# A change to a kernel

A Trainium2 kernel in raw Bass for eight cores. Each change is traced through the code before it is run; then its result is given, and at the end why.

## The inputs

From the reference program:

~~~python
kernel_name = 'mk_recurrent_d1_jaxref_1024_2796e7'
def setup_inputs(seed: int = 0):
    np.random.seed(seed)
    _w = jnp.asarray
    def _L0_attn_setup():
        import jax, jax.numpy as jnp
        import numpy as np
        PALACE_N = 64
        PALACE_BLOCK = 8
        def _palace_base():
            pid = jnp.arange(PALACE_N) // PALACE_BLOCK
            intra = pid[:, None] == pid[None, :]
            return jnp.where(intra, 1.0, 0.5).astype(jnp.float32)
        def _get_mask(T, inter_palace_weight):
            base = _palace_base()
            ii = jnp.arange(T) % PALACE_N
            base_T = base[ii[:, None], ii[None, :]]
            intra = (base_T == 1.0).astype(jnp.float32)
            inter = (base_T < 1.0).astype(jnp.float32)
            return intra + jax.nn.sigmoid(inter_palace_weight) * inter
        key = jax.random.key(seed)
        ks = jax.random.split(key, 5)
        B, T, D = (4, 2048, 1024)
        x = jax.random.normal(ks[0], (B, T, D), dtype=jnp.float32)
        s = 1.0 / np.sqrt(D)
        Wq = jax.random.normal(ks[1], (D, D), dtype=jnp.float32) * s
        Wk = jax.random.normal(ks[2], (D, D), dtype=jnp.float32) * s
        Wv = jax.random.normal(ks[3], (D, D), dtype=jnp.float32) * s
        inter_palace_weight = jnp.float32(0.1)
        return {'x': x, 'Wq': Wq, 'Wk': Wk, 'Wv': Wv, 'inter_palace_weight': inter_palace_weight}
    _L0_attn_in = _L0_attn_setup()
    def _L0_ffn_setup():
        import jax, jax.numpy as jnp
        import numpy as np
        EPS = 1e-05
        def _quantize(W):
            gamma = jnp.mean(jnp.abs(W))
            return jnp.clip(jnp.round(W / (gamma + EPS)), -1.0, 1.0)
        key = jax.random.key(seed)
        k_x, k_w1, k_b1, k_w2, k_b2 = jax.random.split(key, 5)
        n_embd = 1024
        d_ff = 4 * n_embd
        B, S = (4, 4096)
        bound1 = 1.0 / np.sqrt(n_embd)
        bound2 = 1.0 / np.sqrt(d_ff)
        x = jax.random.normal(k_x, (B, S, n_embd), dtype=jnp.float32)
        W1 = jax.random.uniform(k_w1, (d_ff, n_embd), jnp.float32, -bound1, bound1)
        b1 = jax.random.uniform(k_b1, (d_ff,), jnp.float32, -bound1, bound1)
        W2 = jax.random.uniform(k_w2, (n_embd, d_ff), jnp.float32, -bound2, bound2)
        b2 = jax.random.uniform(k_b2, (n_embd,), jnp.float32, -bound2, bound2)
        return {'x': x, 'W1': W1, 'b1': b1, 'W2': W2, 'b2': b2}
    _L0_ffn_in = _L0_ffn_setup()
    _d = {
        "L0_attn_x": _L0_attn_in["x"],
        "L0_attn_Wq": _L0_attn_in["Wq"],
        "L0_attn_Wk": _L0_attn_in["Wk"],
        "L0_attn_Wv": _L0_attn_in["Wv"],
        "L0_attn_inter_palace_weight": _L0_attn_in["inter_palace_weight"],
        "L0_ffn_W1": _L0_ffn_in["W1"],
        "L0_ffn_b1": _L0_ffn_in["b1"],
        "L0_ffn_W2": _L0_ffn_in["W2"],
        "L0_ffn_b2": _L0_ffn_in["b2"],
    }
    _x0 = _d["L0_attn_x"]
    _d["L0_attn_x"] = jax.random.normal(jax.random.fold_in(jax.random.key(seed), 1), (8, 2048, 1024), dtype=_x0.dtype)
    del _x0
    return _d
~~~

## The kernel

This version passes the check below. Parts that the changes do not touch are left out, as marked.

~~~python
import contextlib
import numpy as np
import concourse.bass as bass
import concourse.mybir as mybir
from concourse.bass_utils import run_bass_kernel_spmd
F32 = mybir.dt.float32
BF16 = mybir.dt.bfloat16
AF = mybir.ActivationFunctionType
ALU = mybir.AluOpType
AX = mybir.AxisListType
T, D, F = 2048, 1024, 4096
H, HD = 16, 64
HP = H // 2
DC = D // 128
KC = T // 128
TS = T // 512
NQ = 4
FCQ = F // NQ // 128
NITP = HP * TS
NGR = NITP * KC // 2
# ... lines 21 to 31 stand in the diff
PRE = [("K", 0, 0), ("Q", 0), ("K", 0, 1), ("K", 0, 2), ("K", 0, 3)]
FFN = []
for _q in range(NQ):
# ... lines 35 to 48 stand in the diff
        slot[THR_SLOT[k]] = ("THR", k)
    free = [g for g in range(NGR) if slot[g] is None]
    vs = [("V", tc) for tc in range(KC)]
    fs = list(FFN)
    for g in free:
        if vs:
            slot[g] = vs.pop(0)
        elif g >= FFN_FROM:
            slot[g] = fs.pop(0)
    return slot, fs
SLOT, TAIL = build_slots()
UNITS = PRE + [u for u in SLOT if u is not None] + TAIL
NPRE = len(PRE)
# ... lines 62 to 68 stand in the diff
for _u in UNITS:
    _n[_u in ON_ACT] += 1
    EV_AT[_u] = _n[_u in ON_ACT]
GAM_AT = {}
for _i in range(NGAM):
# ... lines 74 to 93 stand in the diff
assert len(STAGE) == 2 * NGAM + NQZ
def perm_for(t):
    pid = (np.arange(t) % 64) // 8
    return np.argsort(pid, kind="stable")
def build_nc():
    nc = bass.Bass("TRN2", target_bir_lowering=False)
    xP = nc.dram_tensor("xP", [T, D], F32, kind="ExternalInput").ap()
    xT = nc.dram_tensor("xT", [D, T], F32, kind="ExternalInput").ap()
    wqd = nc.dram_tensor("wqb", [HP * 128, DC * 128], F32, kind="ExternalInput").ap()
    wkd = nc.dram_tensor("wkb", [HP * 128, DC * 128], F32, kind="ExternalInput").ap()
    wvd = nc.dram_tensor("wvb", [2 * 128, DC * 512], F32, kind="ExternalInput").ap()
    w1d = nc.dram_tensor("w1b", [F, D], F32, kind="ExternalInput").ap()
    w2d = nc.dram_tensor("w2b", [F, D], F32, kind="ExternalInput").ap()
    b1d = nc.dram_tensor("b1r", [128, F // 128], F32, kind="ExternalInput").ap()
    b2d = nc.dram_tensor("b2r", [128, DC], F32, kind="ExternalInput").ap()
    ipwd = nc.dram_tensor("ipw", [128, 1], F32, kind="ExternalInput").ap()
    idd = nc.dram_tensor("ident", [128, 128], BF16, kind="ExternalInput").ap()
    outT = nc.dram_tensor("outT", [D, T], F32, kind="ExternalOutput").ap()
    arena = nc.alloc_sbuf_tensor("arena", [128, ARENA], mybir.dt.uint8).ap()
    def at(off, cols, dtype):
        return arena[0:128, off:off + cols * (2 if dtype == BF16 else 4)].bitcast(dtype)
    vt = at(2 * T, HP * KC * 128, BF16)
    s_of = [at(2 * T * p, T, BF16) for p in range(HP)]
    o = 2 * T + 2 * HP * KC * 128
    o_xn = o
    xn = at(o, DC * T, BF16)
    o += 2 * DC * T
    o_att = o
    qb = [at(o + 2048 * i, 1024, BF16) for i in range(2)]
    o += 4096
    kb = [at(o + 2 * T * i, T, BF16) for i in range(2)]
    o += 4 * T
    pt = [at(o + 2048 * i, 1024, BF16) for i in range(PR)]
# ... lines 127 to 132 stand in the diff
    un = [at(o + 1024 * i, 512, BF16) for i in range(2)]
    lnd = at(o + 2048, 512, F32)
    rcp = at(o + 4096, 512, BF16)
    o += 5120
    o_xr = o_att + 2048 * (ER + 4)
    xr = [at(o_xr + 2048 * i if i < 8 else o_xn + 2048 * (i - 8), 512, F32) for i in range(RR)]
    assert o_xr + 2048 * 8 <= o
    ot = [at(o_att + 2048 * i, 512, F32) for i in range(ER)]
    cb = [at(o_att + 2048 * (ER + i), 512, F32) for i in range(3)]
    gb = [at(o_att + 2048 * (ER + 3) + 1024 * i, 512, BF16) for i in range(2)]
    assert o_att + 2048 * (ER + 4) <= o
    o_y = o
    y = at(o, DC * T, BF16)
    o += 2 * DC * T
    o_h = o
    h = at(o, FCQ * T, BF16)
    o += 2 * FCQ * T
    gam = [at(o_y + 8192 * i, 2048, F32) for i in range(GR)]
    wv = [at(o_h + 20480, DC * 512, BF16), at(o_y + 8192 * GR, DC * 512, BF16)]
    xs = [at(o_h + 4096 * i, 1024, F32) for i in range(XR)]
    xh = [at(o_h + 16384 + 2048 * i, 1024, BF16) for i in range(2)]
    stg = [at(o + 4096 * i, 1024, F32) for i in range(SR)]
    o += 4096 * SR
    wz = [at(o + 2048 * i, 1024, BF16) for i in range(QR)]
    o += 2048 * QR
    lt = at(o, 1024, BF16)
    o += 2048
    ident = at(o, 128, BF16)
# ... lines 161 to 163 left out
    b2r = at(o, DC, F32)
# ... lines 165 to 167 left out
    gsum = [at(o + 32 * i, 1, F32) for i in range(2)]
# ... lines 169 to 171 left out
    onesf = at(o, 128, F32)
# ... lines 173 to 181 left out
    ones32 = at(o, 32, BF16)
    o += 64
    assert o <= ARENA, o
    PS = nc.alloc_psum_tensor("PS", [128, 4096], F32).ap()
    PSh = PS.bitcast(BF16)
    def bank(i):
        return PS[:, 512 * i:512 * (i + 1)]
    def v_heads(half, kc):
# ... lines 190 to 202 stand in the diff
    d_id, d_b1, d_b2, d_ipw = sem("d_id"), sem("d_b1"), sem("d_b2"), sem("d_ipw")
    d_x = [sem(f"d_x{i}") for i in range(XR)]
    d_wv = [sem(f"d_wv{i}") for i in range(2)]
    d_wq, d_wk = sem("d_wq"), sem("d_wk")
    d_gam = [sem(f"d_gam{i}") for i in range(GR)]
    d_stg = [sem(f"d_stg{i}") for i in range(SR)]
    d_xr = [sem(f"d_xr{i}") for i in range(RR)]
    d_out = [sem(f"d_out{i}") for i in range(ER)]
# ... lines 211 to 218 stand in the diff
    def wait_out_of_psum(e, units):
        on_v = [EV_AT[u] for u in units if u not in ON_ACT]
        on_a = [EV_AT[u] for u in units if u in ON_ACT]
        if on_v:
# ... lines 223 to 228 stand in the diff
                e.wait_ge(v_xh, tc - XR + 1)
            e.dma_start(out=xs[tc % XR][:], in_=xP[tc * 128:(tc + 1) * 128, :]).then_inc(d_x[tc % XR], 16)
            if tc == 0:
                e.dma_start(out=ident[:], in_=idd[:]).then_inc(d_id, 16)
            if tc == XR - 1:
                e.dma_start(out=ipwt[:], in_=ipwd[:]).then_inc(d_ipw, 16)
                e.dma_start(out=b1r[:], in_=b1d[:]).then_inc(d_b1, 16)
                e.dma_start(out=b2r[:], in_=b2d[:]).then_inc(d_b2, 16)
        for kind, i in STAGE:
            if kind == "gam":
                src = (w1d if i < NGAM else w2d)[256 * (i % NGAM):256 * (i % NGAM + 1), :]
                if i >= GR:
                    e.wait_ge(v_gam, i - GR + 1)
                e.dma_start(out=gam[i % GR][:], in_=src.rearrange("(b p) n -> p b n", p=128)
                            ).then_inc(d_gam[i % GR], 16)
            else:
                qi, j = i // 16, i % 16
                row = (qi * 8 + j % 8) * 128
                if i >= SR:
                    e.wait_ge(v_qz, i - SR + 1)
                e.dma_start(out=stg[i % SR][:], in_=(w1d if j < 8 else w2d)[row:row + 128, :]
                            ).then_inc(d_stg[i % SR], 16)
    def gpsimd_program(e):
        e.wait_ge(d_x[0], 16)
        e.dma_start(out=wv[0][:], in_=wvd[0:128, :]).then_inc(d_wv[0], 16)
        e.dma_start(out=wk[:], in_=wkd[0:128, :]).then_inc(d_wk, 16)
        e.dma_start(out=wq[:], in_=wqd[0:128, :]).then_inc(d_wq, 16)
        e.wait_ge(v_xh, KC - 4)
        e.dma_start(out=wv[1][:], in_=wvd[128:256, :]).then_inc(d_wv[1], 16)
        for hp in range(1, HP):
            e.wait_ge(p_u, U_OF[("K", hp - 1, TS - 1)] + 1)
            e.dma_start(out=wk[:], in_=wkd[hp * 128:(hp + 1) * 128, :]).then_inc(d_wk, 16)
            e.wait_ge(p_u, U_OF[("Q", hp * TS - 1)] + 1)
            e.dma_start(out=wq[:], in_=wqd[hp * 128:(hp + 1) * 128, :]).then_inc(d_wq, 16)
        e.wait_ge(v_s, NITP)
        for i, u in enumerate(LASTF2):
            dc, ts = u[2], u[3]
            if i == ER:
                e.wait_ge(p_u, U_OF[("F1", NQ - 1, FCQ - 1, TS - 1)] + 1)
            if i >= RR:
                e.wait_ge(v_o, i - RR + 1)
# ... lines 270 to 337 stand in the diff
                e.wait_ge(a_xn, tc - 1)
            for c in range(DC):
                mm = e.transpose(PSh[:, 1024 * (tc % 2) + 128 * c:1024 * (tc % 2) + 128 * (c + 1)],
                                 xh[tc % 2][:, c * 128:(c + 1) * 128], ident[:])
            mm.then_inc(p_tr, 1)
        def v_first(tc):
            e.wait_ge(a_xn, tc + 1)
            if tc >= 2:
                e.wait_ge(a_v, tc - 1)
            for c in range(DC):
                mm = e.matmul(bank(2 + tc % 2), xn[:, c * T + tc * 128:c * T + (tc + 1) * 128],
                              wv[0][:, c * 512:(c + 1) * 512], start=(c == 0), stop=(c == DC - 1))
            mm.then_inc(p_v, 1)
        e.wait_ge(d_id, 16)
        for tc in range(KC):
            transposes(tc)
            if tc == 1:
                e.wait_ge(d_wv[0], 16)
            if tc >= 1:
                v_first(tc - 1)
            if tc >= 4 and tc % 4 == 0:
                unit(("K", 0, tc // 4 - 1))
                if tc == 4:
# ... lines 361 to 403 stand in the diff
                    mm = e.matmul(bank(4)[32 * q:32 * q + 32, :], vt[:, col:col + 32],
# ... lines 405 to 446 stand in the diff
            e.wait_ge(p_tr, tc + 1)
            e.activation(out=xn.rearrange("p (c t) -> p c t", c=DC)[:, :, tc * 128:(tc + 1) * 128],
                         in_=PSh[:, 1024 * (tc % 2):1024 * (tc % 2 + 1)].rearrange("p (c t) -> p c t", c=DC),
                         func=AF.Copy).then_inc(a_xn, 1)
        def to_vt(tc):
            e.wait_ge(p_v, tc + 1)
            e.activation(out=v_heads(0, tc), in_=bank(2 + tc % 2).rearrange("p (h c) -> p h c", h=4),
                         func=AF.Copy).then_inc(a_v, 1)
        e.wait_ge(v_c, 1)
        for tc in range(KC):
# ... lines 457 to 470 left out
        to_xn(KC - 1)
        to_vt(KC - 2)
        to_vt(KC - 1)
        def exps(gi):
            b = 1024 * (gi % 2)
            e.wait_ge(p_s, gi + 1)
            if gi >= PR:
# ... lines 478 to 484 stand in the diff
                         scale=0.125, bias=-4.0).then_inc(a_exp, 1)
        def ln_den(itp):
            e.wait_ge(v_d, itp + 1)
            e.activation(out=lnd[0:64, :], in_=lnd[0:64, :], func=AF.Ln).then_inc(a_ln, 1)
        def recip(itp, hh):
            e.wait_ge(a_ln, itp + 1)
            if itp >= 1:
# ... lines 492 to 504 stand in the diff
        def send(n):
            dc, ts = LASTF2[n][2], LASTF2[n][3]
            e.wait_ge(v_o, n + 1)
            e.dma_start(out=outT[dc * 128:(dc + 1) * 128, ts * 512:(ts + 1) * 512],
                        in_=ot[n % ER][:]).then_inc(d_out[n % ER], 16)
        e.wait_ge(d_b1, 16)
        for u in TAIL:
# ... lines 512 to 518 stand in the diff
                e.wait_ge(p_u, U_OF[u] + 1)
                if n >= 2:
# ... lines 521 to 527 stand in the diff
            send(n)
        for i in range(ER):
            e.wait_ge(d_out[i], 16 * (len(LASTF2) // ER))
    def vector_program(e):
        e.memset(epsT[:], 1e-5).then_inc(v_c, 1)
        e.memset(ones32[:], 1.0).then_inc(v_c, 1)
        e.memset(onesf[:], 1.0).then_inc(v_c, 1)
# ... lines 535 to 542 left out
            e.bn_aggr(out=bmv[tc % 2][:], in_=bst[tc % 2][:]).then_inc(v_mv, 1)
        def normalise(tc):
            e.wait_ge(a_rs, tc + 1)
            e.wait_ge(v_mv, tc + 1)
            if tc >= 2:
                e.wait_ge(p_tr, tc - 1)
            e.tensor_scalar(out=xh[tc % 2][:], in0=xs[tc % XR][:], scalar1=bmv[tc % 2][:, 0:1],
# ... lines 550 to 556 stand in the diff
                if hp >= 2:
                    e.wait_ge(p_s, (hp - 1) * TS * KC)
                e.tensor_copy(out=kb[hp % 2][:, ts * 512:(ts + 1) * 512], in_=src).then_inc(v_u, 1)
            elif u[0] == "Q":
                itp = u[1]
                if itp == 0:
                    e.wait_ge(v_sg, 2)
                if itp >= 2:
                    e.wait_ge(p_s, (itp - 1) * KC)
                e.tensor_single_scalar(out=qb[itp % 2][:, 256:768], in_=src, scalar=sig[:, 0:1], op=ALU.mult)
                e.tensor_copy(out=qb[itp % 2].rearrange("p (a c) -> p a c", a=4)[:, 0:4:3, :],
                              in_=src.rearrange("p (a c) -> p a c", a=2)).then_inc(v_u, 1)
            elif u[0] == "V":
                e.tensor_copy(out=v_heads(1, u[1]), in_=src.rearrange("p (h c) -> p h c", h=4)).then_inc(v_u, 1)
            elif u[0] == "THR":
                k = u[1]
                e.tensor_scalar(out=thr[k][:], in0=src[:, 0:1], scalar1=0.5 / (D * F), scalar2=0.5e-5,
                                op0=ALU.mult, op1=ALU.add).then_inc(v_u, 1)
                e.wait_ge(v_u, EV_AT[u])
                e.tensor_single_scalar(out=thrn[k][:], in_=thr[k][:], scalar=-1.0, op=ALU.mult).then_inc(v_thr, 1)
            elif u[0] == "F1":
                qi, fc, ts = u[1], u[2], u[3]
                if F_OF[u] == 0:
                    e.wait_ge(d_b1, 16)
                e.tensor_scalar(out=h[:, fc * T + ts * 512:fc * T + (ts + 1) * 512], in0=src,
                                scalar1=b1r[:, qi * FCQ + fc:qi * FCQ + fc + 1], scalar2=0.0,
                                op0=ALU.add, op1=ALU.max).then_inc(v_u, 1)
            else:
                qi, dc, ts = u[1], u[2], u[3]
                yt = y[:, dc * T + ts * 512:dc * T + (ts + 1) * 512]
                if qi == 0:
                    if (dc, ts) == (0, 0):
                        e.wait_ge(d_b2, 16)
                    e.tensor_single_scalar(out=yt, in_=src, scalar=b2r[:, dc:dc + 1], op=ALU.add).then_inc(v_u, 1)
                else:
                    e.wait_ge(v_u, EV_AT[("F2", qi - 1, dc, ts)])
                    e.tensor_tensor(out=yt, in0=yt, in1=src, op=ALU.add).then_inc(v_u, 1)
        def absolute_sum(i):
            e.wait_ge(d_gam[i % GR], 16 * (i // GR + 1))
            e.tensor_reduce(out=gred[:, i:i + 1], in_=gam[i % GR][:], axis=AX.X, op=ALU.add,
                            apply_absolute_value=True).then_inc(v_gam, 1)
            if i % NGAM == NGAM - 1:
                k = i // NGAM
                e.wait_ge(v_gam, i + 1)
                e.tensor_reduce(out=gsum[k][:], in_=gred[:, k * NGAM:(k + 1) * NGAM], axis=AX.X,
                                op=ALU.add).then_inc(v_gs, 1)
        def quantise(n):
            k = n // 8 % 2
            e.wait_ge(v_thr, k + 1)
            e.wait_ge(d_stg[n % SR], 16 * (n // SR + 1))
            if n >= 1:
                e.wait_ge(v_qz, n)
            e.tensor_single_scalar(out=lt[:], in_=stg[n % SR][:], scalar=thrn[k][:, 0:1],
                                   op=ALU.is_lt).then_inc(v_lt, 1)
            e.wait_ge(v_lt, n + 1)
            if n >= QR:
# ... lines 613 to 638 stand in the diff
            for hh in range(2):
# ... lines 640 to 646 stand in the diff
            dc, ts = LASTF2[n][2], LASTF2[n][3]
            e.wait_ge(a_u, EV_AT[LASTF2[n]])
            if n == 0:
                e.wait_ge(v_s, NITP)
            if n >= 3:
                e.wait_ge(v_o, n - 2)
            e.tensor_tensor(out=cb[n % 3][:], in0=gb[n % 2][:], in1=s_of[dc][:, ts * 512:(ts + 1) * 512],
                            op=ALU.mult).then_inc(v_cb, 1)
        def result(n):
# ... lines 656 to 659 left out
            e.tensor_tensor(out=ot[n % ER][:], in0=cb[n % 3][:], in1=xr[n % RR][:], op=ALU.add).then_inc(v_o, 1)
        stats(0)
        for tc in range(KC):
            if tc + 1 < KC:
                stats(tc + 1)
            normalise(tc)
            if tc == XR + 1:
                e.wait_ge(a_sg, 1)
                e.tensor_single_scalar(out=sgp[:], in_=sge[:], scalar=1.0, op=ALU.add).then_inc(v_sg, 1)
                e.wait_ge(v_sg, 1)
                e.reciprocal(out=sig[:], in_=sgp[:]).then_inc(v_sg, 1)
            if tc >= 6 and tc % 4 == 2:
                out_of_psum(("K", 0, tc // 4 - 1))
# ... lines 673 to 692 stand in the diff
                quantise(0)
            if THR_EV.get(g - 2) == 0:
# ... lines 695 to 704 stand in the diff
            elif u[0] == "F2":
                n = LASTF2.index(u)
                product(n)
                if n >= 1:
                    result(n - 1)
            if quant_after(F_OF[u]) is not None:
                quantise(quant_after(F_OF[u]))
# ... lines 712 to 720 left out
def _blocks(wT, rows, cols):
    k, n = wT.shape[0] // rows, wT.shape[1] // cols
    return np.ascontiguousarray(wT.reshape(k, rows, n, cols).transpose(2, 1, 0, 3)).reshape(n * rows, k * cols)
def _prep_inputs(x, Wq, Wk, Wv, ipw, W1, b1, W2, b2):
    import ml_dtypes
    perm = perm_for(T)
    wqb = _blocks(np.asarray(Wq, dtype=np.float32).T, 128, 128)
    wkb = _blocks(np.asarray(Wk, dtype=np.float32).T, 128, 128)
    wvb = _blocks(np.asarray(Wv, dtype=np.float32).T, 128, 512)
    w1b = _blocks(np.asarray(W1, dtype=np.float32).T, 128, 128)
    w2T = np.asarray(W2, dtype=np.float32).T
    w2b = np.concatenate([_blocks(w2T[q * (F // NQ):(q + 1) * (F // NQ)], 128, 128) for q in range(NQ)])
    b1r = np.ascontiguousarray(np.asarray(b1, dtype=np.float32).reshape(F // 128, 128).T)
    b2r = np.ascontiguousarray(np.asarray(b2, dtype=np.float32).reshape(D // 128, 128).T)
    ipw_ = np.full((128, 1), np.asarray(ipw, dtype=np.float32).reshape(()), dtype=np.float32)
    ident = np.eye(128, dtype=ml_dtypes.bfloat16)
    x = np.asarray(x, dtype=np.float32)
    in_maps = []
    for c in range(x.shape[0]):
        xP = np.ascontiguousarray(x[c][perm])
        in_maps.append({"xP": xP, "xT": np.ascontiguousarray(xP.T), "wqb": wqb, "wkb": wkb, "wvb": wvb,
                        "w1b": w1b, "w2b": w2b, "b1r": b1r, "b2r": b2r, "ipw": ipw_, "ident": ident})
    return in_maps, perm
def kernel(L0_attn_x, L0_attn_Wq, L0_attn_Wk, L0_attn_Wv, L0_attn_inter_palace_weight,
# ... lines 745 to 751 left out
    out = np.empty((B, T, D), dtype=np.float32)
    for c in range(B):
        out[c][perm] = np.asarray(res.results[c]["outT"]).T
    return out
~~~

## The check

Each version is built for the chip and then run in the instruction-level simulator with its race detector on. The run must end, and the outputs must be finite and agree with the reference within bounds. A version can fail by a data race, a semaphore race, a deadlock, NaN or inf, wrong values, a read of memory that it has not written, or a refusal by the build. The simulator fills memory that was never written with NaN and refuses most reads of bytes that still belong to an earlier tile.

## Change 1, to the kernel above

~~~diff
--- before.py
+++ after.py
@@ -21,11 +21,11 @@
 NGAM = F * D // (128 * 2048)
 ARENA = 206816
 XR = 4
-PR = 6
-TR = 6
+PR = 10
+TR = 5
 NRAW = 7
-QR = 4
-SR = 3
+QR = 3
+SR = 2
 GR = 3
 ER = 8
 RR = 24
@@ -35,14 +35,16 @@
     FFN += [("F1", _q, fc, ts) for fc in range(FCQ) for ts in range(TS)]
     FFN += [("F2", _q, dc, ts) for dc in range(DC) for ts in range(TS)]
 F_OF = {u: i for i, u in enumerate(FFN)}
-THR_SLOT = (23, 56)
-FFN_FROM = 25
+THR_SLOT = (23, 57)
+FFN_FROM = 26
+NVIS = NGR // 4
 def build_slots():
     slot = [None] * NGR
     for i in range(1, NITP):
-        slot[8 * i - 3] = ("Q", i)
+        slot[8 * i - 5] = ("Q", i)
     for hp in range(1, HP):
-        for ts, back in enumerate((16, 13, 10, 7)):
+        for ts, back in enumerate((17, 14, 11, 8)):
+            assert slot[32 * hp - back] is None
             slot[32 * hp - back] = ("K", hp, ts)
     for k in range(2):
         assert slot[THR_SLOT[k]] is None
@@ -62,7 +64,32 @@
 NATT = len(UNITS) - len(TAIL)
 U_OF = {u: i for i, u in enumerate(UNITS)}
 LASTF2 = [("F2", NQ - 1, dc, ts) for dc in range(DC) for ts in range(TS)]
-BANK = [6 + i % 2 if i < NATT else (i - NATT) % 8 for i in range(len(UNITS))]
+def den_turn(v):
+    return v % 2 == 1 or v // 2 < NRAW
+def plan_banks():
+    bank, before = {}, {}
+    for i, u in enumerate(PRE):
+        bank[u], before[u] = 6 + i % 2, PRE[i - 2] if i >= 2 else None
+    free = [(5, None), (7, PRE[-2]), (6, PRE[-1])]
+    for g in range(NGR):
+        if g >= 2 and SLOT[g - 2] is not None:
+            free.append((bank[SLOT[g - 2]], SLOT[g - 2]))
+        if g >= 4 and g % 4 == 0 and den_turn(g // 4 - 1):
+            d = ("DEN", g // 4 - 1)
+            bank[d], before[d] = free.pop(0)
+            free.append((bank[d], d))
+        if SLOT[g] is not None:
+            bank[SLOT[g]], before[SLOT[g]] = free.pop(0)
+    for u in SLOT[NGR - 2:]:
+        free.append((bank[u], u))
+    d = ("DEN", NVIS - 1)
+    bank[d], before[d] = free.pop(0)
+    free.append((bank[d], d))
+    last = dict(free)
+    for n, u in enumerate(TAIL):
+        bank[u], before[u] = n % 8, TAIL[n - 8] if n >= 8 else last.get(n)
+    return bank, before
+BANK, BEFORE = plan_banks()
 ON_ACT = {u for u in TAIL if u[0] == "F1"} | set(LASTF2)
 EV_AT = {}
 _n = [0, 0]
@@ -74,20 +101,20 @@
     GAM_AT.setdefault((7 * _i) // 5, []).append(_i)
 for _i in range(NGAM):
     GAM_AT.setdefault(25 + (9 * _i) // 5, []).append(NGAM + _i)
-THR_EV = {THR_SLOT[0] + 1: 0, THR_SLOT[1] + 1: 1}
+THR_EV = {THR_SLOT[0] + 2: 0, THR_SLOT[1] + 2: 1}
 NQZ = len(FFN) // 4
 def quant_after(f):
     return f // 4 + 2 if f % 4 == 1 and f // 4 + 2 < NQZ else None
 STAGE = []
-for _g in range(NGR + 1):
+for _g in range(NGR + 2):
     STAGE += [("gam", i) for i in GAM_AT.get(_g, [])]
     if THR_EV.get(_g) == 0:
         STAGE.append(("qz", 0))
     if THR_EV.get(_g - 2) == 0:
         STAGE.append(("qz", 1))
-    if _g >= 1 and SLOT[_g - 1] in F_OF:
-        if quant_after(F_OF[SLOT[_g - 1]]) is not None:
-            STAGE.append(("qz", quant_after(F_OF[SLOT[_g - 1]])))
+    if _g >= 2 and SLOT[_g - 2] in F_OF:
+        if quant_after(F_OF[SLOT[_g - 2]]) is not None:
+            STAGE.append(("qz", quant_after(F_OF[SLOT[_g - 2]])))
 for _u in TAIL:
     if quant_after(F_OF[_u]) is not None:
         STAGE.append(("qz", quant_after(F_OF[_u])))
@@ -127,6 +154,7 @@
     o += 2048 * PR
     tt = [at(o + 2048 * i, 1024, BF16) for i in range(TR)]
     o += 2048 * TR
+    dh = tt[0].bitcast(F32)
     wq = at(o, 1024, BF16)
     wk = at(o + 2048, 1024, BF16)
     o += 4096
@@ -190,13 +218,10 @@
         return vt.rearrange("p (h k c) -> p h k c", h=HP, k=KC)[:, 4 * half:4 * half + 4, kc, :]
     def t_at(g):
         return g - 8 * NRAW + 1
-    DEN = [("raw", g) for g in range(8 * NRAW)] + [("sum", g) for g in range(8 * NRAW, NGR, 4)]
-    DEN_AT = {}
-    for n, (kind, g) in enumerate(DEN):
-        DEN_AT.setdefault(g + 2 if kind == "raw" else g + 5, []).append(n)
-    DEN_OF = {g: n + 1 for n, (kind, g) in enumerate(DEN)}
     def den_end(itp):
-        return DEN_OF[8 * itp + (7 if itp < NRAW else 4)]
+        return 8 * min(itp + 1, NRAW) + 2 * max(itp + 1 - NRAW, 0)
+    def quad(g):
+        return tt[g // 2 % 4] if g % 2 == 0 else tt[4]
     es = contextlib.ExitStack()
     def sem(name):
         return es.enter_context(nc.semaphore(name))
@@ -211,8 +236,9 @@
     p_tr, p_v, p_u, p_s, p_pv, p_d = sem("p_tr"), sem("p_v"), sem("p_u"), sem("p_s"), sem("p_pv"), sem("p_d")
     a_sg, a_lnv, a_rs, a_xn, a_v = sem("a_sg"), sem("a_lnv"), sem("a_rs"), sem("a_xn"), sem("a_v")
     a_exp, a_ln, a_rc, a_u = sem("a_exp"), sem("a_ln"), sem("a_rc"), sem("a_u")
+    a_n, a_dh = sem("a_n"), sem("a_dh")
     v_c, v_sg, v_st, v_mv, v_xh = sem("v_c"), sem("v_sg"), sem("v_st"), sem("v_mv"), sem("v_xh")
-    v_u, v_n, v_s, v_t = sem("v_u"), sem("v_n"), sem("v_s"), sem("v_t")
+    v_u, v_s, v_t = sem("v_u"), sem("v_s"), sem("v_t")
     v_f, v_dc, v_d, v_rc = sem("v_f"), sem("v_dc"), sem("v_d"), sem("v_rc")
     v_gam, v_gs, v_thr, v_lt, v_qz = sem("v_gam"), sem("v_gs"), sem("v_thr"), sem("v_lt"), sem("v_qz")
     v_cb, v_o = sem("v_cb"), sem("v_o")
@@ -223,6 +249,17 @@
             e.wait_ge(v_u, max(on_v))
         if on_a:
             e.wait_ge(a_u, max(on_a))
+    def wait_bank(e, owner):
+        if owner is None:
+            return
+        if owner[0] != "DEN":
+            wait_out_of_psum(e, [owner])
+        elif owner[1] % 2 == 0:
+            e.wait_ge(a_dh, owner[1] // 2 + 1)
+        elif owner[1] // 2 < NRAW:
+            e.wait_ge(v_dc, 2 * (owner[1] // 2) + 1)
+        else:
+            e.wait_ge(v_d, owner[1] // 2 + 1)
     def sync_program(e):
         for tc in range(KC):
             if tc >= XR:
@@ -270,68 +307,72 @@
             e.dma_start(out=xr[i % RR][:], in_=xT[dc * 128:(dc + 1) * 128, ts * 512:(ts + 1) * 512]
                         ).then_inc(d_xr[i % RR], 16)
     def tensor_program(e):
-        def eight(out, stationary, moving, strips, first=True):
-            for c in range(8):
-                if not strips:
-                    mm = e.matmul(out, stationary[:, c * 128:(c + 1) * 128], moving[c],
-                                  start=(first and c == 0), stop=(c == 7))
-                    continue
-                for q in range(4):
-                    mm = e.matmul(out[32 * q:32 * q + 32, :],
-                                  stationary[:, c * 128 + 32 * q:c * 128 + 32 * q + 32], moving[c],
-                                  start=(first and c == 0), stop=(c == 7), tile_position=(0, 32 * q))
-            mm.then_inc(p_u, 1)
-        def unit(u):
-            i = U_OF[u]
-            out = bank(BANK[i])
-            strips = NPRE <= i < NATT
-            before = [j for j in range(i) if BANK[j] == BANK[i]]
-            if before:
-                wait_out_of_psum(e, [UNITS[before[-1]]])
-            if u[0] == "K":
-                hp, ts = u[1], u[2]
-                if ts == 0:
-                    e.wait_ge(d_wk, 16 * (hp + 1))
-                eight(out, wk, [xn[:, c * T + ts * 512:c * T + (ts + 1) * 512] for c in range(DC)], strips)
-            elif u[0] == "Q":
-                hp, ts = u[1] // TS, u[1] % TS
-                if ts == 0:
-                    e.wait_ge(d_wq, 16 * (hp + 1))
-                eight(out, wq, [xn[:, c * T + ts * 512:c * T + (ts + 1) * 512] for c in range(DC)], strips)
-            elif u[0] == "V":
-                tc = u[1]
-                if tc == 0:
-                    e.wait_ge(d_wv[1], 16)
-                for c in range(DC):
-                    for q in range(4):
-                        col = c * T + tc * 128 + 32 * q
-                        mm = e.matmul(out[32 * q:32 * q + 32, :], xn[:, col:col + 32],
-                                      wv[1][:, c * 512:(c + 1) * 512],
-                                      start=(c == 0), stop=(c == DC - 1), tile_position=(0, 32 * q))
-                mm.then_inc(p_u, 1)
+        def begin(u):
+            wait_bank(e, BEFORE[u])
+            if u[0] == "K" and u[2] == 0:
+                e.wait_ge(d_wk, 16 * (u[1] + 1))
+            elif u[0] == "Q" and u[1] % TS == 0:
+                e.wait_ge(d_wq, 16 * (u[1] // TS + 1))
+            elif u[0] == "V" and u[1] == 0:
+                e.wait_ge(d_wv[1], 16)
             elif u[0] == "THR":
                 e.wait_ge(v_gs, u[1] + 1)
-                e.matmul(out[:, 0:1], onesf[:], gsum[u[1]][:], start=True, stop=True).then_inc(p_u, 1)
-            elif u[0] == "F1":
-                n = F_OF[u] // 4
-                ts = u[3]
+            elif u[0] == "F1" and u[3] == 0:
+                e.wait_ge(v_qz, F_OF[u] // 4 + 1)
+            elif u[0] == "F2":
+                qi, dc, ts = u[1], u[2], u[3]
                 if ts == 0:
-                    e.wait_ge(v_qz, n + 1)
-                eight(out, wz[n % QR], [xn[:, c * T + ts * 512:c * T + (ts + 1) * 512] for c in range(DC)], strips)
-            else:
-                n = F_OF[u] // 4
-                qi, dc, ts = u[1], u[2], u[3]
-                last = qi == NQ - 1
-                if ts == 0:
-                    e.wait_ge(v_qz, n + 1)
+                    e.wait_ge(v_qz, F_OF[u] // 4 + 1)
                 if dc == 0:
                     wait_out_of_psum(e, [("F1", qi, fc, ts) for fc in range(FCQ)])
-                if last:
+                if qi == NQ - 1:
                     wait_out_of_psum(e, [("F2", qi - 1, dc, ts)])
-                    e.matmul(out, ident[:], y[:, dc * T + ts * 512:dc * T + (ts + 1) * 512],
-                             start=True, stop=False)
-                eight(out, wz[n % QR], [h[:, c * T + ts * 512:c * T + (ts + 1) * 512] for c in range(FCQ)], strips,
-                      first=not last)
+        def stationary(u, c):
+            if u[0] == "V":
+                return xn[:, c * T + u[1] * 128:c * T + (u[1] + 1) * 128]
+            w = {"K": wk, "Q": wq}[u[0]] if u[0] in ("K", "Q") else wz[F_OF[u] // 4 % QR]
+            return w[:, c * 128:(c + 1) * 128]
+        def moving(u, c):
+            if u[0] == "V":
+                return wv[1][:, c * 512:(c + 1) * 512]
+            ts = u[1] % TS if u[0] == "Q" else u[-1]
+            return (h if u[0] == "F2" else xn)[:, c * T + ts * 512:c * T + (ts + 1) * 512]
+        def unit(u):
+            begin(u)
+            out = bank(BANK[u])
+            last = u[0] == "F2" and u[1] == NQ - 1
+            if last:
+                dc, ts = u[2], u[3]
+                e.matmul(out, ident[:], y[:, dc * T + ts * 512:dc * T + (ts + 1) * 512],
+                         start=True, stop=False)
+            for c in range(8):
+                mm = e.matmul(out, stationary(u, c), moving(u, c),
+                              start=(c == 0 and not last), stop=(c == 7))
+            mm.then_inc(p_u, 1)
+        def row_half(u, hh, c):
+            rows = slice(64 * hh, 64 * hh + 64)
+            out = bank(BANK[u])
+            if u[0] == "THR":
+                if c == 0:
+                    mm = e.matmul(out[:, 0:1], onesf[rows, :], gsum[u[1]][rows, :],
+                                  start=(hh == 0), stop=(hh == 1), tile_position=(64 * hh, 0))
+                    if hh == 1:
+                        mm.then_inc(p_u, 1)
+                return
+            mm = e.matmul(out, stationary(u, c)[rows, :], moving(u, c)[rows, :],
+                          start=(hh == 0 and c == 0), stop=(hh == 1 and c == 7), tile_position=(64 * hh, 0))
+            if hh == 1 and c == 7:
+                mm.then_inc(p_u, 1)
+        def slot(g, part):
+            upper = SLOT[g] if g < NGR else None
+            lower = SLOT[g - 1] if g >= 1 else None
+            for c in range(4 * part, 4 * part + 4):
+                if upper is not None:
+                    if c == 0:
+                        begin(upper)
+                    row_half(upper, 0, c)
+                if lower is not None:
+                    row_half(lower, 1, c)
         def transposes(tc):
             e.wait_ge(v_xh, tc + 1)
             if tc >= 2:
@@ -361,43 +402,36 @@
                     unit(("Q", 0))
         v_first(KC - 1)
         unit(("K", 0, TS - 1))
-        def scores(g):
-            itp, j = g // 8, g % 8
-            hp, qs = itp // TS, itp % TS
-            if g == 0:
+        def scores(gi):
+            itp, kc = gi // KC, gi % KC
+            hp, qs, j = itp // TS, itp % TS, kc // 2
+            if gi == 0:
                 e.wait_ge(a_xn, KC)
                 e.wait_ge(a_v, KC)
-            if j == 0:
+            if kc == 0:
                 wait_out_of_psum(e, [("Q", itp)])
-            if j % 2 == 0 and qs == 0:
-                wait_out_of_psum(e, [("K", hp, j // 2)])
-            q0, q1 = 256, 768
-            step = None
-            if j // 2 == qs:
-                q0, step = (0, 512) if j % 2 == 0 else (256, 512)
-            for kc in (2 * j, 2 * j + 1):
-                gi = itp * KC + kc
-                b = 2 * (kc % 2)
-                if gi >= 2:
-                    e.wait_ge(a_exp, gi - 1)
-                for hh in range(2):
-                    rows = slice(64 * hh, 64 * hh + 64)
-                    if step is None:
-                        rhs = qb[itp % 2][rows, q0:q1]
-                    else:
-                        rhs = qb[itp % 2].rearrange("p (b s c) -> p b s c", b=2, s=2)[rows, :, q0 // 256, :]
-                    mm = e.matmul(bank(b + hh), kb[hp % 2][rows, kc * 128:(kc + 1) * 128], rhs,
-                                  start=True, stop=True, tile_position=(64 * hh, 0))
-                mm.then_inc(p_s, 1)
-        def pv(g):
-            itp, j = g // 8, g % 8
+            if kc % 4 == 0 and qs == 0:
+                wait_out_of_psum(e, [("K", hp, kc // 4)])
+            if gi >= 2:
+                e.wait_ge(a_exp, gi - 1)
+            for hh in range(2):
+                rows = slice(64 * hh, 64 * hh + 64)
+                if j // 2 == qs:
+                    rhs = qb[itp % 2].rearrange("p (b s c) -> p b s c", b=2, s=2)[rows, :, j % 2, :]
+                else:
+                    rhs = qb[itp % 2][rows, 256:768]
+                mm = e.matmul(bank(2 * (kc % 2) + hh), kb[hp % 2][rows, kc * 128:(kc + 1) * 128], rhs,
+                              start=True, stop=True, tile_position=(64 * hh, 0))
+            mm.then_inc(p_s, 1)
+        def pv(v):
+            itp = v // 2
             hp = itp // TS
-            if j == 0 and itp >= 1:
-                e.wait_ge(v_n, itp)
-            if g == HP // 2 * TS * 8:
+            if v % 2 == 0 and itp >= 1:
+                e.wait_ge(a_n, itp)
+            if v == NVIS // 2:
                 wait_out_of_psum(e, [("V", tc) for tc in range(KC)])
-            for kc in (2 * j, 2 * j + 1):
-                gi = itp * KC + kc
+            for gi in range(8 * v, 8 * v + 8):
+                kc = gi % KC
                 e.wait_ge(a_exp, gi + 1)
                 for q in range(4):
                     col = 128 * (hp * KC + kc) + 32 * q
@@ -405,42 +439,43 @@
                                   pt[gi % PR][:, 512 * (q // 2):512 * (q // 2) + 512],
                                   start=(kc == 0), stop=(kc == KC - 1), tile_position=(0, 32 * q))
                 mm.then_inc(p_pv, 1)
-        def den(n):
-            kind, g = DEN[n]
-            itp = g // 8
-            first = g % 8 == 0
-            last = g % 8 == (7 if kind == "raw" else 4)
-            if first and itp >= 1:
-                e.wait_ge(v_d, itp)
-            if kind == "raw":
-                two = [pt[(2 * g) % PR], pt[(2 * g + 1) % PR]]
+        def den(v):
+            itp = v // 2
+            out = bank(BANK["DEN", v])
+            wait_bank(e, BEFORE["DEN", v])
+            if itp < NRAW:
+                tiles = [(pt[(8 * v + 2 * i) % PR], pt[(8 * v + 2 * i + 1) % PR]) for i in range(4)]
             else:
-                two = [tt[g % TR], tt[(g + 2) % TR]]
-                e.wait_ge(v_f, (g - 8 * NRAW) // 2 + 2)
-            for q in range(4):
-                mm = e.matmul(bank(5)[32 * q:32 * q + 32, :], ones32[:],
-                              two[q // 2][:, 512 * (q % 2):512 * (q % 2) + 512],
-                              start=first, stop=last, tile_position=(0, 32 * q))
-            mm.then_inc(p_d, 1)
+                tiles = [(quad(8 * itp + 4 * i), quad(8 * itp + 4 * i + 2)) for i in range(2)]
+            for i, two in enumerate(tiles):
+                if itp >= NRAW:
+                    e.wait_ge(v_f, 4 * (itp - NRAW) + 2 * i + 2)
+                for q in range(4):
+                    mm = e.matmul(out[32 * q:32 * q + 32, :], ones32[:],
+                                  two[q // 2][:, 512 * (q % 2):512 * (q % 2) + 512],
+                                  start=(i == 0), stop=(i == len(tiles) - 1), tile_position=(0, 32 * q))
+                mm.then_inc(p_d, 1)
         e.wait_ge(v_c, 3)
         for g in range(NGR):
-            scores(g)
+            scores(2 * g)
             if g >= 1:
-                pv(g - 1)
-            for n in DEN_AT.get(g, []):
-                den(n)
-            if SLOT[g] is not None:
-                unit(SLOT[g])
-        pv(NGR - 1)
+                slot(g - 1, 1)
+            scores(2 * g + 1)
+            if g >= 4 and g % 4 == 0:
+                pv(g // 4 - 1)
+                if den_turn(g // 4 - 1):
+                    den(g // 4 - 1)
+            slot(g, 0)
+        slot(NGR - 1, 1)
+        slot(NGR, 0)
+        slot(NGR, 1)
+        pv(NVIS - 1)
+        den(NVIS - 1)
         for n, u in enumerate(TAIL):
             if n == 0:
                 e.wait_ge(a_exp, NITP * KC)
-            if n == 1:
-                den(len(DEN) - 1)
             if n == 4:
-                e.wait_ge(v_n, NITP)
-            if n == 5:
-                e.wait_ge(v_d, NITP)
+                e.wait_ge(a_n, NITP)
             unit(u)
     def scalar_program(e):
         def to_xn(tc):
@@ -478,7 +513,7 @@
                 e.wait_ge(p_pv, gi - PR + 1)
                 old = (gi - PR) // 2
                 if old < 8 * NRAW:
-                    e.wait_ge(p_d, DEN_OF[old])
+                    e.wait_ge(p_d, old + 1)
                 else:
                     e.wait_ge(v_t, t_at(old))
             e.activation(out=pt[gi % PR][:], in_=PS[:, b:b + 1024], func=AF.Exp,
@@ -492,13 +527,28 @@
                 e.wait_ge(v_s, itp)
             e.activation(out=rcp[64 * hh:64 * hh + 32, :], in_=lnd[32 * hh:32 * hh + 32, :], func=AF.Exp,
                          scale=-1.0).then_inc(a_rc, 1)
+        def numerators(itp):
+            e.wait_ge(p_pv, (itp + 1) * KC)
+            if itp >= 2:
+                e.wait_ge(v_s, itp - 1)
+            e.activation(out=un[itp % 2][:], in_=bank(4), func=AF.Copy).then_inc(a_n, 1)
+        def first_half_den(itp):
+            e.wait_ge(p_d, 8 * itp + 4)
+            if itp >= 1:
+                e.wait_ge(v_d, itp)
+            e.activation(out=dh[:], in_=bank(BANK["DEN", 2 * itp]), func=AF.Copy).then_inc(a_dh, 1)
         for g in range(NGR):
             exps(2 * g)
             exps(2 * g + 1)
-            if g >= 8 and g % 8 == 2:
+            if g >= 8 and g % 8 == 0:
+                numerators(g // 8 - 1)
+            if g >= 8 and g % 8 == 4:
                 ln_den(g // 8 - 1)
-            if g >= 8 and g % 8 in (3, 4):
-                recip(g // 8 - 1, g % 8 - 3)
+                recip(g // 8 - 1, 0)
+                recip(g // 8 - 1, 1)
+            if g % 8 == 4 and g // 8 < NRAW:
+                first_half_den(g // 8)
+        numerators(NITP - 1)
         ln_den(NITP - 1)
         recip(NITP - 1, 0)
         recip(NITP - 1, 1)
@@ -512,7 +562,7 @@
             if u[0] == "F1":
                 qi, fc, ts = u[1], u[2], u[3]
                 e.wait_ge(p_u, U_OF[u] + 1)
-                e.activation(out=h[:, fc * T + ts * 512:fc * T + (ts + 1) * 512], in_=bank(BANK[U_OF[u]]),
+                e.activation(out=h[:, fc * T + ts * 512:fc * T + (ts + 1) * 512], in_=bank(BANK[u]),
                              func=AF.Relu, bias=b1r[:, qi * FCQ + fc:qi * FCQ + fc + 1]).then_inc(a_u, 1)
             elif u in ON_ACT:
                 n = LASTF2.index(u)
@@ -521,7 +571,7 @@
                     e.wait_ge(v_cb, n - 1)
                 else:
                     e.wait_ge(v_s, NITP)
-                e.activation(out=gb[n % 2][:], in_=bank(BANK[U_OF[u]]), func=AF.Silu).then_inc(a_u, 1)
+                e.activation(out=gb[n % 2][:], in_=bank(BANK[u]), func=AF.Silu).then_inc(a_u, 1)
                 if n >= 3:
                     send(n - 3)
         for n in range(len(LASTF2) - 3, len(LASTF2)):
@@ -550,7 +600,7 @@
                             scalar2=rsd[tc % 2][:, 0:1], op0=ALU.subtract, op1=ALU.mult).then_inc(v_xh, 1)
         def out_of_psum(u):
             i = U_OF[u]
-            src = bank(BANK[i])
+            src = bank(BANK[u])
             e.wait_ge(p_u, i + 1)
             if u[0] == "K":
                 hp, ts = u[1], u[2]
@@ -613,26 +663,33 @@
                 e.wait_ge(p_u, U_OF[FFN[4 * (n - QR) + 3]] + 1)
             e.scalar_tensor_tensor(out=wz[n % QR][:], in0=stg[n % SR][:], scalar=thr[k][:, 0:1], in1=lt[:],
                                    op0=ALU.is_gt, op1=ALU.subtract).then_inc(v_qz, 1)
-        def numerators(itp):
-            e.wait_ge(p_pv, (itp + 1) * KC)
-            e.tensor_copy(out=un[itp % 2][:], in_=bank(4)).then_inc(v_n, 1)
         def tile_sum(g):
             e.wait_ge(a_exp, 2 * g + 2)
-            if g - TR >= 8 * NRAW:
-                e.wait_ge(p_d, DEN_OF[(g - TR) // 4 * 4])
-            e.tensor_tensor(out=tt[g % TR][:], in0=pt[(2 * g) % PR][:], in1=pt[(2 * g + 1) % PR][:],
+            if g % 2 == 0 and g - 8 >= 8 * NRAW:
+                e.wait_ge(p_d, den_end(g // 8 - 1))
+            e.tensor_tensor(out=quad(g)[:], in0=pt[(2 * g) % PR][:], in1=pt[(2 * g + 1) % PR][:],
                             op=ALU.add).then_inc(v_t, 1)
         def four_sum(g):
             e.wait_ge(v_t, t_at(g + 1))
-            e.tensor_tensor(out=tt[g % TR][:], in0=tt[g % TR][:], in1=tt[(g + 1) % TR][:],
+            e.tensor_tensor(out=quad(g)[:], in0=quad(g)[:], in1=quad(g + 1)[:],
                             op=ALU.add).then_inc(v_f, 1)
         def denominators(itp):
+            out = bank(BANK["DEN", 2 * itp + 1])
             e.wait_ge(p_d, den_end(itp))
-            if itp >= 1:
+            if itp < NRAW:
+                e.wait_ge(a_dh, itp + 1)
+                e.tensor_tensor(out=dh[:], in0=dh[:], in1=out, op=ALU.add).then_inc(v_dc, 1)
+                e.wait_ge(v_dc, 2 * itp + 1)
+                if itp >= 1:
+                    e.wait_ge(a_rc, 2 * itp)
+                e.tensor_copy(out=lnd[0:64, :], in_=dh[64:128, :]).then_inc(v_dc, 1)
+                e.wait_ge(v_dc, 2 * itp + 2)
+                e.tensor_tensor(out=lnd[0:64, :], in0=lnd[0:64, :], in1=dh[0:64, :], op=ALU.add).then_inc(v_d, 1)
+            else:
                 e.wait_ge(a_rc, 2 * itp)
-            e.tensor_copy(out=lnd[0:64, :], in_=bank(5)[64:128, :]).then_inc(v_dc, 1)
-            e.wait_ge(v_dc, itp + 1)
-            e.tensor_tensor(out=lnd[0:64, :], in0=lnd[0:64, :], in1=bank(5)[0:64, :], op=ALU.add).then_inc(v_d, 1)
+                e.tensor_copy(out=lnd[0:64, :], in_=out[64:128, :]).then_inc(v_dc, 1)
+                e.wait_ge(v_dc, itp + NRAW + 1)
+                e.tensor_tensor(out=lnd[0:64, :], in0=lnd[0:64, :], in1=out[0:64, :], op=ALU.add).then_inc(v_d, 1)
         def attended(itp):
             hp, qs = itp // TS, itp % TS
             e.wait_ge(a_rc, 2 * itp + 2)
@@ -640,7 +697,7 @@
                 e.tensor_copy(out=rcp[64 * hh + 32:64 * hh + 64, :],
                               in_=rcp[64 * hh:64 * hh + 32, :]).then_inc(v_rc, 1)
             e.wait_ge(v_rc, 2 * itp + 2)
-            e.wait_ge(v_n, itp + 1)
+            e.wait_ge(a_n, itp + 1)
             e.tensor_tensor(out=s_of[hp][:, qs * 512:(qs + 1) * 512], in0=un[itp % 2][:],
                             in1=rcp[:], op=ALU.mult).then_inc(v_s, 1)
         def product(n):
@@ -673,20 +730,22 @@
                 if tc == 6:
                     out_of_psum(("Q", 0))
         out_of_psum(("K", 0, TS - 1))
-        for g in range(NGR + 1):
-            done = SLOT[g - 1] if g >= 1 else None
-            if done is not None:
+        for g in range(NGR + 2):
+            done = SLOT[g - 2] if g >= 2 else None
+            sums = 8 * NRAW < g <= NGR
+            sums_first = sums and g % 8 == 0
+            if done is not None and not sums_first:
                 out_of_psum(done)
-            if g >= 8 and g % 8 == 0:
-                numerators(g // 8 - 1)
-            if g > 8 * NRAW:
+            if sums:
                 tile_sum(g - 1)
-            if g >= 8 and g % 8 == 1:
+            if sums and g % 2 == 0:
+                four_sum(g - 2)
+            if done is not None and sums_first:
+                out_of_psum(done)
+            if 8 <= g < NGR and g % 8 == 0:
                 denominators(g // 8 - 1)
             if g >= 8 and g % 8 == 6:
                 attended(g // 8 - 1)
-            if g >= 8 * NRAW + 2 and g % 2 == 0:
-                four_sum(g - 2)
             for i in GAM_AT.get(g, []):
                 absolute_sum(i)
             if THR_EV.get(g) == 0:
@@ -695,10 +754,9 @@
                 quantise(1)
             if done in F_OF and quant_after(F_OF[done]) is not None:
                 quantise(quant_after(F_OF[done]))
+        denominators(NITP - 1)
         for n, u in enumerate(TAIL):
-            if n == 2:
-                denominators(NITP - 1)
-            if n == 5:
+            if n == 4:
                 attended(NITP - 1)
             if u not in ON_ACT:
                 out_of_psum(u)
~~~

### Trace

1. Hunks in order.
- Constants: PR 6→10, TR 6→5, QR 4→3, SR 3→2.
- Slots: Q at 8i−5, K at 32hp−{17,14,11,8}, THR at 23 and 57, FFN from slot 26.
- `plan_banks` gives units and denominators banks 5, 6, 7 with a recorded previous owner.
- STAGE and THR_EV move one slot later. `dh` aliases `tt[0]`. `den_end` is rewritten and `quad` is new.
- Semaphores: `a_n` and `a_dh` appear, `v_n` goes, `wait_bank` is new.
- PE: units are split into two 64-row halves over successive slots. `scores` is per kc, `pv` covers 8 kc per visit, `den` runs per visit.
- ACT: `numerators` and `first_half_den`.
- DVE: `tile_sum`, `denominators` and the loop order.

2. Space. pt grows 4·2048 = 8192. tt loses 2048, wz 2048 and stg 4096, so the net is 0 bytes. `o_xr` = o_att+24576, so xr 0..7 ends at o_att+40960. The end after un/lnd/rcp is o_att + 4096+8192+20480+10240+4096+5120 = o_att+52224. Both asserts hold.

3. Slot collisions. Q sits at 3 mod 8. K sits at 7, 2, 5 and 0 mod 8. THR 23 misses K 15, 18, 21, 24, and 57 is 1 mod 8. Free slots below 26 number 18, and V takes 16 of them (last is 20). Then f0 is at 26, f1..f7 at 28..34, f25 at 61, f28..f30 at 64..66, f31 at 68, f32 at 69.

4. Half-unit order. Slot g runs `row_half(upper, 0, c)` and `row_half(lower, 1, c)`, with lower = SLOT[g−1]. The second half of SLOT[g−1] is issued after `begin(SLOT[g])`, so does any begin wait for the unit in the slot before? F2 with dc 0 waits for `("F1", qi, fc, ts) for fc`, the same ts only. f32 (slot 69) waits for f28 (slot 64), and f35 (slot 72) for f31 (slot 68). f31 ends in slot(69,1), before slot(72,0). For these F2 waits the distance is always at least four units, so they make no cycle. The last-quarter F2 wait looks 32 units back.

5. Bank ownership. `free.append((bank[SLOT[g-2]], SLOT[g-2]))` happens at g. SLOT[g−2]'s last matmul is in slot(g−1,1), issued in PE iteration g before `den` and slot(g,0). Three banks exist; one holds SLOT[g−1], so two are free when a den pops. The den is re-appended behind the other, so SLOT[g] takes that other one. The list never empties. At the end SLOT[254] and SLOT[255] are FFN units, so `bank[u]` exists. TAIL n=0..3 are covered by `a_exp` 512, n=4 by `a_n` 32, and n=5..7 by `last`.

6. Two row tiles accumulate into one bank. The Trainium skill (PSUM) says different row tiles may not access one bank at the same time. Can r0(u,7) and r1(u,0) overlap? Normally `scores(2g+1)` lies between: its hh=0 matmul uses row tile 0 and must follow r0(u,7), and its hh=1 matmul on rows 64.. precedes r1(u,0). MATMULs start and end in program order. After the loop, slot(255,1) ends with r0(255,7), r1(254,7), then r1(255,0). The last one needs row tile 64 and follows a 512-column matmul that began after r0(255,7). Overlap is closed there too, though by a thin margin. Interleaved upper and lower halves use different banks. Each split unit has start only on hh=0, c=0 and stop on hh=1, c=7 (THR: hh=1, c=0).

7. `p_u` order. Each unit increments at hh=1, c=7; THR at hh=1, c=0 in slot(g+1,0), after its predecessor's slot(g,1). The order equals UNITS, and so does `v_u`. THR's operands `onesf[rows, :]` and `gsum[k][rows, :]` both start at partition 0 or 64, matching tile positions (0,0) and (64,0).

8. pt ring. pv(v) comes after scores(8v+9). That needs exp(8v+7), which needs `p_pv` ≥ 8v−2, met by pv(v−1). pv(v) then waits for `a_exp` 8v+8. The next score, 8v+10, needs exp(8v+8), whose `p_pv` need is 8v−1. No cycle. At the end exp(511) needs `p_pv` 502, and pv(62) gives 504. In the raw part `p_d` rises 4 per visit, so pair `old` is read at `old + 1`. From pair 56 on, `v_t` guards instead.

9. Denominator counts. `den_end(6)` = 56 and `den_end(7)` = 58, matching four tiles per raw visit and two per summed item. `v_dc` after raw items is 14; itp=7 waits for 7+7+1 = 15. v_f for itp 7 reaches 4 with four_sum(62) at vector iteration 64, and PE iteration 64 waits for 4. Can that vector iteration wait on PE first? `sums_first` puts the sums ahead of `out_of_psum(done)`, and `tile_sum(63)` needs only exp(127). It closes.

10. `dh` alias of `tt[0]`. ACT writes it at g=8itp+4 after `v_d` ≥ itp. DVE adds after `a_dh` ≥ itp+1, waits on `v_dc`, copies rows 64..127, then adds rows 0..63; both SBUF inputs start in quadrant 0. The last use is denominators(6) in vector iteration 56. tile_sum(56), the first writer of tt[0], is in iteration 57 on the same in-order engine.

11. tt reuse. quad(64) is tt[0] again and waits for `p_d` ≥ den_end(7). Odd tiles share tt[4]: four_sum reads it after `v_t`, and the next odd tile_sum is two tile_sums later on the same FIFO engine.

12. Bank release of dens. An even owner is released by `a_dh` after the ACT read. An odd raw owner is released by `v_dc` 2·itp+1, which is the instruction that reads the bank. A summed owner is released by `v_d`, after both reads. All three releases follow the last read.

13. ACT numerators(itp) at g=8(itp+1) waits for pv(2itp+1), issued in PE iteration g after scores needing exp(2g−1) only. `un` is protected by `v_s` ≥ itp−1, and bank 4 by `a_n` before the next first pv. attended waits for `a_n` and `a_rc`. ACT's recip at 8k+4 precedes attended at 8k+6.

14. FFN rings. quantise(n) runs after unit 4(n−2)+1 and needs unit 4(n−3)+3, which is earlier, so QR=3 suffices. Staging i waits for quantise(i−2), always earlier in vector order, and STAGE mirrors the vector loop with `_g - 2` and NGR+2. quantise(8) comes at iteration 63; THR 1 is out at iteration 59. THR 0 needs `v_gs` from iteration 21, and quantise(0) at iteration 25 precedes f0's wait at PE slot 26. The last second-matrix gam is at 52, before slot 57.

15. xr 0..7 now overlay pt 6..9 and tt 0..3. The loads wait for `v_s` 32, which follows `a_n` (all pv) and the last `p_d`. s_of[hp] covers vt of hp−1, whose pv ended under an earlier `a_n`.

16. No fault stands. The riskiest access is the split accumulation of one bank from row tiles 0 and 64, closed by the intervening matmuls on the same row tiles and in-order completion. The residual doubt is the fp32 THR matmul under a row tile, on which the Trainium skill does not say. The forecast is a pass.

Verdict before the run: it passes the check (chance of passing: 80 in 100).

### Result

The version failed with a data race.

~~~text
PsumBankConflict: PSUM bank conflict (core 0): PE WRITE(PS) and the earlier PE WRITE(PS) both use PSUM bank 5, partitions 0-31, and nothing orders them: the earlier instruction is PE instruction #310 and engine PE is only synchronized with PE instructions through #300. PSUM collision: two Tensor Engine matmuls from different row tiles (stationary operands at SBUF partitions 0 and 64, tiling mode 64x128) write the same PSUM bank quadrant (partitions 0-127 and 0-127) without ordering. The PE array runs different row tiles of one tiling mode concurrently; on trn2 this is NRT error 1004 (PSUM_COLLISION) at 4 or more fp32 columns per matmul and silently wrong sums at 1-2 columns.
Prior Instruction I-429 :  PE Matmult out=[dt.float32@PS_set+2560:[[4096, 128], [1, 512]]] in=[dt.bfloat16@arena_set+76800:[[103408, 64], [1, 512]], dt.bfloat16@arena_set+32768:[[103408, 64], [1, 128]]] start_tensor_calc=False stop_tensor_calc=False tile_size=(64, 128) tile_position=(0, 0) 
Current Instruction I-435 :  PE Matmult out=[dt.float32@PS_set+2560:[[4096, 128], [1, 512]]] in=[dt.bfloat16@arena_set+6691328:[[103408, 64], [1, 512]], dt.bfloat16@arena_set+6636544:[[103408, 64], [1, 128]]] start_tensor_calc=False stop_tensor_calc=False tile_size=(64, 128) tile_position=(64, 0) 
~~~

## Trying a fix

Step 6 of the trace looked at this hazard and wrongly cleared it. The message's prior instruction I-429, PE #310 (row tile 0), is `row_half(V0, 0, 7)`: its stationary offset 32768 is seven steps of 2048 elements past `xn` at 18432. The current one, I-435, is `row_half(V0, 1, 0)`: 6636544 less 64 rows of 103408 is 18432. Both write bank 5. The matmuls of `scores(1)` lie between them, but program order does not order the writes of different row tiles of one tiling mode to one PSUM bank quadrant, and PE was synchronized only through #300. The new `row_half` split set this off, for most slot units, `THR` and the drain after the loop included. A repair can make PE wait for the completion of the first half's last matmul before the second half's first write. A counter inside `row_half` covers all of these places and keeps the split. Score pairs use separate banks, and a bank's next owner waits for its evacuation.

~~~diff
--- before.py
+++ after.py
@@ -238,4 +238,5 @@
     a_exp, a_ln, a_rc, a_u = sem("a_exp"), sem("a_ln"), sem("a_rc"), sem("a_u")
     a_n, a_dh = sem("a_n"), sem("a_dh")
+    p_h = sem("p_h")
     v_c, v_sg, v_st, v_mv, v_xh = sem("v_c"), sem("v_sg"), sem("v_st"), sem("v_mv"), sem("v_xh")
     v_u, v_s, v_t = sem("v_u"), sem("v_s"), sem("v_t")
@@ -351,4 +352,6 @@
             mm.then_inc(p_u, 1)
         def row_half(u, hh, c):
+            if hh == 1 and c == 0:
+                e.wait_ge(p_h, U_OF[u] - NPRE + 1)
             rows = slice(64 * hh, 64 * hh + 64)
             out = bank(BANK[u])
@@ -357,11 +360,10 @@
                     mm = e.matmul(out[:, 0:1], onesf[rows, :], gsum[u[1]][rows, :],
                                   start=(hh == 0), stop=(hh == 1), tile_position=(64 * hh, 0))
-                    if hh == 1:
-                        mm.then_inc(p_u, 1)
+                    mm.then_inc(p_u if hh == 1 else p_h, 1)
                 return
             mm = e.matmul(out, stationary(u, c)[rows, :], moving(u, c)[rows, :],
                           start=(hh == 0 and c == 0), stop=(hh == 1 and c == 7), tile_position=(64 * hh, 0))
-            if hh == 1 and c == 7:
-                mm.then_inc(p_u, 1)
+            if c == 7:
+                mm.then_inc(p_u if hh == 1 else p_h, 1)
         def slot(g, part):
             upper = SLOT[g] if g < NGR else None
~~~

`p_h` rises once per slot unit in `UNITS` order, and `U_OF[u] - NPRE + 1` names that unit's first half. The increment is always issued before its wait, so no deadlock arises. `THR` may increment just before the previous unit's wait, but it follows the counted increment on PE. No memory is added, only one semaphore. The fp32 `THR` halves and later denominator handovers, hidden so far, remain the main risk. Chance of passing: 80 in 100.

The patched version failed with a data race.

~~~text
RaceCondition: Single-core race (core 0)
WRITE(arena) without proper synchronization with prior op READ(arena) which is DVE instruction #236, but this WRITE is only synchronized with DVE instructions through #235.
Prior Instruction I-13838 : DVE TensorTensor out=[dt.bfloat16@arena_set+52224:[[103408, 128], [1, 1024]]] in=[dt.bfloat16@arena_set+52224:[[103408, 128], [1, 1024]], dt.bfloat16@arena_set+55296:[[103408, 128], [1, 1024]]] op=AluOpType.add  update:S[v_f]++1
Current Instruction I-13848 : DVE TensorTensor out=[dt.bfloat16@arena_set+55296:[[103408, 128], [1, 1024]]] in=[dt.bfloat16@arena_set+43008:[[103408, 128], [1, 1024]], dt.bfloat16@arena_set+44032:[[103408, 128], [1, 1024]]] op=AluOpType.add  update:S[v_t]++1
~~~

### A second try, on top of the first

The first fault is gone; the run shows another that it hid. Elements 52224 and 55296 are `tt[1]` and `tt[4]`. The prior DVE instruction #236, I-13838, is `four_sum(58)`, which reads `tt[4]`. I-13848 is `tile_sum(61)`: it writes `tt[4]` from `pt[2]` and `pt[3]`. DVE is synchronized only through #235, `tile_sum(59)`, whose `v_t` `four_sum(58)` awaited. The change's `quad` gives all odd sums one tile, but `tile_sum` waits only when `g % 2 == 0`; step 11's reliance on the FIFO engine is wrong. An odd sum must await the preceding `four_sum`: `v_f` of 1 for 59, 2 for 61, or `(g - 1 - 8 * NRAW) // 2`. Step 10 has the same slip: `tile_sum(56)` overwrites `dh` after `denominators(6)` read it, covered only by `quantise(7)`'s waits. It should wait for `v_d` of `NRAW`.

~~~diff
--- before.py
+++ after.py
@@ -670,4 +670,8 @@
             if g % 2 == 0 and g - 8 >= 8 * NRAW:
                 e.wait_ge(p_d, den_end(g // 8 - 1))
+            if g % 2 == 1 and g - 3 >= 8 * NRAW:
+                e.wait_ge(v_f, (g - 1 - 8 * NRAW) // 2)
+            if g == 8 * NRAW:
+                e.wait_ge(v_d, NRAW)
             e.tensor_tensor(out=quad(g)[:], in0=pt[(2 * g) % PR][:], in1=pt[(2 * g + 1) % PR][:],
                             op=ALU.add).then_inc(v_t, 1)
~~~

Each new wait counts a DVE instruction issued earlier in the same program, so neither can deadlock: `four_sum(g - 3)` stands one loop turn before `tile_sum(g)`, and `denominators(6)` stands before `tile_sum(56)`. Even tiles are held by `p_d`, which follows the `v_f` waits of `den`. No memory or semaphore is added. The later summed denominators, the tail handover and the numeric result have not been reached yet, so a further hidden fault is the remaining risk. Chance of passing: 82 in 100.

The patched version passed the check.

The run confirms both patches together in the simulator, on no chip. They cure the races and keep the split, giving up overlap of a unit's halves. The `v_d` wait repeats order that `quantise(7)` gives; no run tested it alone. "The matmuls of `scores(1)` lie between them" is false: `scores(3)` does. "`four_sum(g - 3)` stands one loop turn before `tile_sum(g)`" is false: turns 60 and 62 for g = 61. No other place to mend shows.

## Why change 1 failed

The Trainium skill (PSUM) gives the first rule: different row tiles may not access one bank at once, and software must synchronise them. PE's furthest wait before the lower half was `e.wait_ge(a_exp, gi - 1)` in `scores(3)`, a count of 2, which reaches only the end of scores(1). Before the change, units ran over all rows and scores gave each row tile its own bank.

The second rule is the checker's: a later write on DVE needs a wait or an explicit drain that covers the earlier read. Before the change a ring of six tiles had one, `e.wait_ge(p_d, DEN_OF[(g - TR) // 4 * 4])`.

Whether a chip is harmed is unclear: a collision needs simultaneous access, and intervening row-tile-0 matmuls with in-order starts probably separate the first pair; not run.

The trace in hindsight. Step 6 quoted the row-tile warning, then closed it with "MATMULs start and end in program order" and the matmuls between. Queue order was taken for the synchronisation that the skill leaves to software. Both increments of `p_u` in `row_half` stood under `hh == 1`, so the upper half's last matmul raised no count of its own.

Step 6 also called the end of the loop closed "by a thin margin". There only r1(254,7) stands between r0(255,7) and r1(255,0), and it is in the other row tile, so it may run beside r0(255,7). The patched version waits for `p_h` there too.

Step 16 repeated step 6's closing and placed its remaining doubt on THR, whose split the patched version keeps and passes with. Step 11 made the same mistake on DVE, taking a FIFO engine for a wait. Step 10 did so for `dh`, without being reported, since `quantise(7)` happened to wait in between. Step 4 miscounted, without harm: the last-quarter F2 waits for a unit 64 places back in `FFN`, not 32.

To carry over. When a change splits one accumulation into matmuls from different row tiles of one tiling mode that write one PSUM bank, look, before the second tile's first matmul, for an explicit drain on PE or a wait that covers the first tile's last one, on a count raised by that matmul or by a later matmul on PE, directly or through another engine. PE queue order and matmuls in between do not satisfy this checker. When a ring of tiles shrinks, look likewise for a wait before the next write of a tile that covers its last read, even on one engine, where an explicit drain serves too.
